# A change to a kernel

A Trainium2 kernel in Tile for eight cores. Each change is traced through the code before it is run; then its result is given, and at the end why.

## The inputs

From the reference program:

~~~python
kernel_name = 'mk_prb_d1_jaxref_r4_26b9dd'
~~~

The reference program's inputs, by name, type and shape, before any split over the cores:

~~~text
L0_attn_x: bfloat16 [2, 2048, 256]
L0_attn_context: bfloat16 [2, 512, 256]
L0_attn_Wqkvu: bfloat16 [1024, 256]
L0_attn_bqkvu: bfloat16 [1024]
L0_attn_Wout: bfloat16 [256, 256]
L0_attn_bout: bfloat16 [256]
L0_attn_theta: bfloat16 [16, 1, 16]
L0_attn_ln_w: bfloat16 [256]
L0_attn_ln_b: bfloat16 [256]
L0_ffn_W_r: bfloat16 [256, 256]
L0_ffn_W_k: bfloat16 [256, 256]
L0_ffn_W_v: bfloat16 [256, 256]
L0_ffn_mu_r: bfloat16 [256]
L0_ffn_mu_k: bfloat16 [256]
~~~

## The kernel

This version passes the check below.

~~~python
import math
import ml_dtypes
import numpy as np
import concourse.bass as bass
from concourse import mybir
from concourse.libnrt import PhysicalAddress, get_dma_mask_from_physical, logical_to_physical_core_id
F32 = mybir.dt.float32
BF = mybir.dt.bfloat16
AF = mybir.ActivationFunctionType
OP = mybir.AluOpType
ET = mybir.EngineType
CORES = ("core_a", "core_b", "hbm")
NC = 8
EPS = 1e-5
TWO_PI = 6.283185
MAGIC = 12582912.0
def input_shard_spec():
    return {
        "L0_attn_x": (None, CORES, None),
        "L0_attn_Wout": (CORES, None),
        "L0_ffn_W_r": (CORES, None),
        "L0_ffn_W_k": (CORES, None),
        "L0_ffn_W_v": (CORES, None),
    }
def _consts():
    p = np.arange(128)
    c = np.zeros((128, 100), np.float32)
    for core in range(1, NC):
        c[:, core * 8 + core - 1] = 1.0
    c[:, 64:68] = (p[:, None] // 32 == np.arange(4)[None, :])
    c[:, 68:100] = ((p[:, None] // 16) % 2 == (np.arange(32)[None, :] // 16))
    return c
def _turns():
    w = np.arange(2048, dtype=np.float64) / (2.0 * math.pi)
    rows = []
    for _ in range(3):
        piece = w.astype(ml_dtypes.bfloat16)
        rows.append(piece)
        w = w - piece.astype(np.float64)
    return np.stack(rows)
def kernel(tc, ins, outs):
    nc = tc.nc
    nc.scalar.preload_act_table_set("silu_and_others")
    cdram = nc.inline_tensor(_consts(), name="cst_f32")
    pdram = nc.inline_tensor(_turns(), name="turns_bf")
    with tc.sbuf_pool(name="cp", bufs=1) as cp, tc.psum_pool(name="ps", bufs=8) as pp, tc.manual_schedule():
        _body(tc, nc, cp, pp, ins, outs[0], cdram, pdram)
def _body(tc, nc, cp, pp, ins, out, cdram, pdram):
    x = ins["L0_attn_x"]
    bq = ins["L0_attn_bqkvu"]
    def psum(dt=F32):
        return pp.tile([128, 512 if dt == F32 else 1024], dt, name="ps", tag="ps")
    def sb(shape, dt, name):
        return cp.tile(shape, dt, name=name)
    xs = [sb([128, 2, 256], BF, f"x{b}") for b in range(2)]
    wkv = sb([128, 4, 256], BF, "wkv")
    wqu = sb([128, 4, 256], BF, "wqu")
    wb = sb([128, 256], BF, "wb")
    cst = sb([128, 100], F32, "cst")
    turns = sb([3, 2048], BF, "turns")
    theta3 = sb([3, 256], BF, "theta3")
    mur = sb([4, 128], BF, "mur")
    pvr = sb([12, 128], BF, "pvr")
    bkr = sb([1, 256], BF, "bkr")
    bvb = sb([128, 256], BF, "bvb")
    boutb = sb([128, 256], BF, "boutb")
    W = ins["L0_attn_Wqkvu"]
    D = nc.sync.dma_start
    D(out=xs[0][:], in_=x[0].rearrange("(t p) d -> p t d", p=128))
    D(out=theta3[:], in_=ins["L0_attn_theta"][:, :, :].flatten().unsqueeze(0).broadcast_to([3, 256]))
    D(out=turns[:], in_=pdram[:, :])
    D(out=xs[1][:], in_=x[1].rearrange("(t p) d -> p t d", p=128))
    D(out=wkv[:], in_=W[256:768, :].rearrange("(r p) d -> p r d", p=128))
    D(out=boutb[:], in_=ins["L0_attn_bout"][:].unsqueeze(0).broadcast_to([128, 256]))
    D(out=bkr[:], in_=bq[256:512].unsqueeze(0))
    D(out=wb[96:128, :], in_=ins["L0_ffn_W_v"][:, :])
    D(out=bvb[:], in_=bq[512:768].unsqueeze(0).broadcast_to([128, 256]))
    D(out=wqu[:, 0:2, :], in_=W[0:256, :].rearrange("(r p) d -> p r d", p=128))
    D(out=wqu[:, 2:4, :], in_=W[768:1024, :].rearrange("(r p) d -> p r d", p=128))
    for i, n in enumerate(("L0_ffn_mu_r", "L0_ffn_mu_k")):
        D(out=mur[2 * i:2 + 2 * i, :], in_=ins[n][:].rearrange("(c p) -> c p", p=128))
    D(out=cst[:], in_=cdram[:, :])
    D(out=pvr[0:8, :], in_=bq[:].rearrange("(c p) -> c p", p=128))
    for i, n in enumerate(("L0_attn_ln_w", "L0_attn_ln_b")):
        D(out=pvr[8 + 2 * i:10 + 2 * i, :], in_=ins[n][:].rearrange("(c p) -> c p", p=128))
    zed = sb([128, 512], BF, "zed")
    nc.vector.memset(zed[:], 0.0)
    ones = sb([1, 128], BF, "ones")
    nc.vector.memset(ones[:], 1.0)
    mhalf = sb([128, 2], F32, "mhalf")
    nc.vector.memset(mhalf[:], -0.5)
    halfpi = sb([128, 1], F32, "halfpi")
    nc.vector.memset(halfpi[:], math.pi / 2)
    magic = sb([128, 1], F32, "magic")
    nc.vector.memset(magic[:], MAGIC)
    ident = sb([128, 128], BF, "ident")
    def fill(n, cols=512):
        w = psum()
        for _ in range(n):
            nc.tensor.matmul(w[:, 0:cols], zed[:, 0:128], zed[:, 0:cols], start=True, stop=True)
    fill(3)
    pid_pe = nc.tensor.partition_id()
    fill(2)
    mask4 = cst[:, 64:68]
    mask2 = cst[:, 68:100]
    wkvT = sb([128, 2, 4, 128], BF, "wkvT")
    wquT = sb([128, 2, 4, 128], BF, "wquT")
    wtb = sb([128, 8, 2, 4, 32], BF, "wtb")
    sall = [sb([128, 8, 130], BF, f"sall{b}") for b in range(2)]
    pieces = [(0, 0, 0, 64), (0, 0, 64, 64), (0, 1, 0, 128), (1, 0, 0, 128), (1, 1, 0, 64), (1, 1, 64, 64)]
    ybig = [sb([pc[3], 7, 256], BF, f"ybig{i}") for i, pc in enumerate(pieces)]
    ym = [sb([128, 2, 256], BF, f"ym{b}") for b in range(2)]
    xnT = [sb([128, 2, 258], BF, f"xnT{b}") for b in range(2)]
    WO, RV, KV, WV = 0, 1, 2, 3
    with tc.collective(
        replica_groups=[list(range(NC))],
        shared_outs=[wtb[:], sall[0][:], sall[1][:]] + [y[:] for y in ybig],
        sems=9,
    ) as cc:
        nc.gpsimd.memset(ident[:], 0.0)
        nc.gpsimd.affine_select(out=ident[:], in_=ident[:], compare_op=OP.not_equal, fill=1.0, base=0, pattern=[[-1, 128]], channel_multiplier=1)
        for i, n in enumerate(("L0_attn_Wout", "L0_ffn_W_r", "L0_ffn_W_k")):
            nc.gpsimd.dma_start(out=wb[32 * i:32 * i + 32, :], in_=ins[n][:, :])
        V, A, P, T = nc.vector, nc.scalar, nc.gpsimd, nc.tensor
        yT = sb([128, 512], F32, "yT")
        ns = sb([128, 512], F32, "ns")
        ab = sb([128, 512], F32, "ab")
        tab = sb([128, 2, 2, 256], BF, "tab")
        tabT = sb([128, 2, 2, 256], BF, "tabT")
        pturn = psum()
        for t in range(2):
            T.matmul(pturn[:, 256 * t:256 * t + 256], turns[:, bass.ds(pid_pe * 256 + 128 * t, 128)], theta3[:], start=True, stop=True)
        A.activation(yT[:], pturn[:], AF.Identity, bias=magic[:])
        def w_t(src, rs=range(4)):
            pw = psum(BF)
            for r in rs:
                for c in range(2):
                    T.transpose(pw[:, 512 * c + 128 * r:512 * c + 128 * r + 128], src[:, r, 128 * c:128 * c + 128], ident[:])
            return pw
        mv1 = [sb([128, 2, 2], F32, f"mv{b}") for b in range(2)]
        rs1 = [sb([128, 2], F32, f"rs{b}") for b in range(2)]
        def stats_a(st, src):
            for t in range(2):
                V.bn_stats(st[:, t, :], src[t])
        def stats_b(st, mv, ve, rs, between=None):
            for t in range(2):
                V.bn_aggr(mv[:, t, :], st[:, t, :])
                if between:
                    next(between)
            V.tensor_scalar(ve[:], mv[:, :, 1], EPS, None, OP.add)
            P.tensor_tensor(rs[:], ve[:], mhalf[:], OP.pow)
        st1 = [sb([128, 2, 6], F32, f"st{b}") for b in range(2)]
        ve1 = [sb([128, 2], F32, f"ve{b}") for b in range(2)]
        def ln_stats_a(b):
            stats_a(st1[b], [xs[b][:, t, :] for t in range(2)])
        def ln_stats_b(b):
            stats_b(st1[b], mv1[b], ve1[b], rs1[b])
        xnl = [sb([128, 2, 256], BF, f"xn{b}") for b in range(2)]
        def ln_apply(b):
            for t in range(2):
                V.tensor_scalar(xnl[b][:, t, :], xs[b][:, t, :], mv1[b][:, t, 0:1], rs1[b][:, t:t + 1], OP.subtract, OP.mult)
        def transposes4(dst, src):
            for t in range(2):
                for c in range(2):
                    T.transpose(dst[:, c, 128 * t:128 * t + 128], src(t, c), ident[:])
        def x_t(b):
            pt = psum(BF)
            ptv = pt[:, 0:512].rearrange("p (c n) -> p c n", c=2)
            transposes4(ptv, lambda t, c: xnl[b][:, t, 128 * c:128 * c + 128])
            return ptv
        sk = [sb([128, 2, 256], BF, f"sk{b}") for b in range(2)]
        vt = [sb([128, 2, 256], BF, f"vt{b}") for b in range(2)]
        kp = [sb([128, 2, 2, 256], BF, f"kp{b}") for b in range(2)]
        msgS = [sb([128, 130], BF, f"msgS{b}") for b in range(2)]
        def kv_bias():
            pks = [psum(), psum()]
            for pk in pks:
                T.matmul(pk[:, 0:256], ones[:], bkr[:], start=True, stop=False)
            return pks, psum()
        def kv_mm(b, pk):
            pks, pv_ = pk
            def lhs(t, c):
                return xnT[b][:, c, 2 + 128 * t:130 + 128 * t]
            for t in range(2):
                for c in range(2):
                    T.matmul(pv_[:, 256 * t:256 * t + 256], lhs(t, c), wkvT[:, c, 2:4, :], start=(c == 0), stop=(c == 1))
            for t in range(2):
                for c in range(2):
                    T.matmul(pks[t][:, 0:256], lhs(t, c), wkvT[:, c, 0:2, :], start=False, stop=(c == 1))
        def kv_act(b, t, pk):
            A.activation(sk[b][:, t, :], pk[0][t][:, 0:256], AF.Silu)
        def kv_v(b, pk):
            V.tensor_tensor(vt[b][:], pk[1][:].rearrange("p (t n) -> p t n", t=2), bvb[:].unsqueeze(1).broadcast_to([128, 2, 256]), OP.add)
        def kv_rot(b, t):
            V.tensor_tensor(kp[b][:, :, t, :], sk[b][:, t, :].unsqueeze(1).broadcast_to([128, 2, 256]), tab[:, :, t, :], OP.mult)
        def s_mm(b):
            pS = psum()
            pSv = pS[:, 0:128].rearrange("p (q n) -> p q n", q=4)
            for t in range(2):
                for q in range(4):
                    c, g = q // 2, q % 2
                    for j in range(4):
                        o = 128 * c + 32 * j
                        T.matmul(
                            pSv[32 * j:32 * j + 32, q, :], kp[b][:, g, t, o:o + 32], vt[b][:, t, o:o + 32],
                            start=(t == 0 and q == 0), stop=(t == 1), skip_group_check=True, tile_position=(0, 32 * j),
                        )
            return pSv
        def s_msg(b, pSv):
            V.tensor_tensor(msgS[b][:, 0:128].rearrange("p (q n) -> p q n", q=4), pSv, mask2.unsqueeze(1).broadcast_to([128, 4, 32]), OP.mult)
        def s_send(b):
            cc.remote_dma_broadcast_einops(sall[b][:], msgS[b][:], remote_sem=cc.sems[1 + b], repeat="R p n -> S p R n")
            cc.wait_inc(cc.sems[1 + b], 16, acquire=[sall[b][:]])
        def proj_t(b, r0):
            ps = [psum(), psum()]
            for m in range(2):
                for c in range(2):
                    T.matmul(ps[m][:, 0:256], wquT[:, c, r0 + m, :], xnT[b][:, c, 2:258], start=(c == 0), stop=(c == 1))
            return ps
        qs = [sb([128, 2, 256], BF, f"qs{b}") for b in range(2)]
        qp = [sb([128, 2, 2, 256], BF, f"qp{b}") for b in range(2)]
        ut = [sb([128, 2, 256], BF, f"ut{b}") for b in range(2)]
        wow = sb([128, 2, 256], BF, "wow")
        wob = sb([128, 2, 256], BF, "wob")
        def q_act(b, ps):
            for m in range(2):
                A.activation(qs[b][:, m, :], ps[m][:, 0:256], AF.Silu, bias=pv[:, m:m + 1])
        def u_act(b, ps):
            for m in range(2):
                A.activation(ut[b][:, m, :], ps[m][:, 0:256], AF.Identity, bias=pv[:, 6 + m:7 + m])
        def wout_scale(i, dst, cs=(0, 1)):
            for c in cs:
                P.tensor_scalar(dst[:, c, :].rearrange("p (r n) -> p r n", r=8), wtb[:, :, c, WO, :], pv[:, 8 + 2 * i + c:9 + 2 * i + c], 1.0, OP.mult, OP.mult)
        dx = [sb([128, 2, 256], BF, f"dx{b}") for b in range(2)]
        mx = [[sb([128, 2, 256], BF, f"mx{b}{w}") for w in range(2)] for b in range(2)]
        mix = [[sb([128, 2, 256], BF, f"mix{b}{w}") for w in range(2)] for b in range(2)]
        def shift_diff(eng, b):
            eng.tensor_tensor(dx[b][:, :, 1:256], xnT[b][:, :, 3:258], xnT[b][:, :, 2:257], OP.subtract)
        def shift_mul(eng, b, w, cs=(0, 1)):
            for c in cs:
                if eng is A:
                    eng.activation(mx[b][w][:, c, 1:256], dx[b][:, c, 1:256], AF.Copy, scale=mu[:, w, c:c + 1])
                elif eng is P:
                    eng.tensor_scalar(mx[b][w][:, c, 1:256], dx[b][:, c, 1:256], mu[:, w, c:c + 1], 1.0, OP.mult, OP.mult)
                else:
                    eng.tensor_scalar(mx[b][w][:, c, 1:256], dx[b][:, c, 1:256], mu[:, w, c:c + 1], None, OP.mult)
        def shift_add(eng, b, w):
            eng.tensor_tensor(mix[b][w][:, :, 1:256], mx[b][w][:, :, 1:256], xnT[b][:, :, 2:257], OP.add)
        def boundary(b):
            tmp = sb([128, 2, 8], F32, f"btmp{b}")
            xp = sb([128, 2], F32, f"xp{b}")
            d0 = sb([128, 2], F32, f"d0{b}")
            m0 = sb([128, 2, 2], F32, f"m0{b}")
            V.tensor_tensor(tmp[:], sall[b][:, :, 128:130].rearrange("p r c -> p c r"), prevm[:].unsqueeze(1).broadcast_to([128, 2, 8]), OP.mult)
            yield
            V.tensor_reduce(xp[:], tmp[:], mybir.AxisListType.X, OP.add)
            yield
            V.tensor_tensor(d0[:], xnT[b][:, :, 2], xp[:], OP.subtract)
            yield
            V.tensor_tensor(m0[:], mu[:], d0[:].unsqueeze(1).broadcast_to([128, 2, 2]), OP.mult)
            yield
            for w in range(2):
                V.tensor_tensor(mix[b][w][:, :, 0], m0[:, w], xp[:], OP.add)
            yield
        def ffn_r(b):
            pr = psum()
            for t in range(2):
                for c in range(2):
                    T.matmul(pr[:, 256 * t:256 * t + 256], mix[b][0][:, c, 128 * t:128 * t + 128], wtb[:, :, c, RV, :], start=(c == 0), stop=(c == 1))
            return pr
        def ffn_k(b):
            pk = psum()
            for m in range(2):
                for c in range(2):
                    for j in range(4):
                        T.matmul(pk[32 * j:32 * j + 32, 256 * m:256 * m + 256], wtb[:, 4 * m + j, c, KV, :], mix[b][1][:, c, :], start=(c == 0), stop=(c == 1), skip_group_check=True, tile_position=(0, 32 * j))
            return pk
        kr = [sb([128, 512], BF, f"kr{b}") for b in range(2)]
        k2 = [sb([128, 2, 256], BF, f"k2{b}") for b in range(2)]
        rt = [sb([128, 512], BF, f"rt{b}") for b in range(2)]
        f = [sb([128, 512], F32, f"f{b}") for b in range(2)]
        def ffn_v(b):
            pw = psum()
            for t in range(2):
                for c in range(2):
                    T.matmul(pw[:, 256 * t:256 * t + 256], k2[b][:, c, 128 * t:128 * t + 128], wtb[:, :, c, WV, :], start=(c == 0), stop=(c == 1))
            return pw
        def s_sum(b):
            ps = psum()
            for r in range(8):
                T.matmul(ps[:, 0:128], ident[:], sall[b][:, r, 0:128], start=(r == 0), stop=(r == 7))
            return ps
        Dd = [sb([128, 4, 4, 32], BF, f"D{b}") for b in range(2)]
        def expand(b, ps):
            V.tensor_tensor(
                Dd[b][:], ps[:, 0:128].rearrange("p (q n) -> p q n", q=4).unsqueeze(2).broadcast_to([128, 4, 4, 32]),
                mask4.unsqueeze(1).unsqueeze(3).broadcast_to([128, 4, 4, 32]), OP.mult)
        def out_mm(b):
            pos = []
            for t in range(2):
                po = psum()
                for c in range(2):
                    for g in range(2):
                        T.matmul(po[:, 128 * c:128 * c + 128], qp[b][:, g, c, 128 * t:128 * t + 128], Dd[b][:, 2 * c + g].rearrange("p j n -> p (j n)"), start=(g == 0), stop=(g == 1))
                pos.append(po)
            return pos
        mv2 = [sb([128, 2, 2], F32, f"mv2{b}") for b in range(2)]
        rs2 = [sb([128, 2], F32, f"rs2{b}") for b in range(2)]
        on = [sb([128, 2, 256], BF, f"on{b}") for b in range(2)]
        z = [sb([128, 2, 256], BF, f"z{b}") for b in range(2)]
        def out_stats(b, pos, between=None):
            st = sb([128, 2, 6], F32, f"st2{b}")
            stats_a(st, [po[:, 0:256] for po in pos])
            if between:
                next(between)
            stats_b(st, mv2[b], sb([128, 2], F32, f"ve2{b}"), rs2[b], between)
        nmr = [sb([128, 2], F32, f"nmr{b}") for b in range(2)]
        def out_shift(b, ts):
            for t in ts:
                V.tensor_scalar(nmr[b][:, t:t + 1], mv2[b][:, t, 0:1], rs2[b][:, t:t + 1], -1.0, OP.mult, OP.mult)
        def out_norm(b, t, pos, eng):
            if eng is A:
                A.activation(on[b][:, t, :], pos[t][:, 0:256], AF.Identity, scale=rs2[b][:, t:t + 1], bias=nmr[b][:, t:t + 1])
            else:
                V.tensor_scalar(on[b][:, t, :], pos[t][:, 0:256], mv2[b][:, t, 0:1], rs2[b][:, t:t + 1], OP.subtract, OP.mult)
        def out_t(b, ts):
            pt = psum(BF)
            for t in ts:
                for c in range(2):
                    T.transpose(pt[:, 256 * t + 128 * c:256 * t + 128 * c + 128], on[b][:, t, 128 * c:128 * c + 128], ident[:])
            return pt
        def out_gate(b, t, pt):
            V.tensor_tensor(z[b][:, :, 128 * t:128 * t + 128], pt[:, 256 * t:256 * t + 256].rearrange("p (c n) -> p c n", c=2), ut[b][:, :, 128 * t:128 * t + 128], OP.mult)
        xb = [sb([128, 2, 256], BF, f"xb{b}") for b in range(2)]
        def x_bias(b):
            P.tensor_tensor(xb[b][:], xs[b][:], boutb[:].unsqueeze(1).broadcast_to([128, 2, 256]), OP.add)
        def residual_x(b, ts):
            pz = psum()
            sl = slice(256 * ts[0], 256 * ts[-1] + 256)
            T.matmul(pz[:, sl], ident[:], xb[b][:].rearrange("p t n -> p (t n)")[:, sl], start=True, stop=False, skip_group_check=True)
            return pz
        def residual_u(b, ts, pz):
            for t in ts:
                for c in range(2):
                    T.matmul(pz[:, 256 * t:256 * t + 256], ut[b][:, c, 128 * t:128 * t + 128], wob[:, c, :], start=False, stop=False, skip_group_check=True)
        def out_proj(b, t, pz):
            for c in range(2):
                T.matmul(pz[:, 256 * t:256 * t + 256], z[b][:, c, 128 * t:128 * t + 128], wow[:, c, :], start=False, stop=(c == 1), skip_group_check=True)
        def result(b, t, pz):
            V.tensor_tensor(ym[b][:, t, :], pz[:, 256 * t:256 * t + 256], f[b][:, 256 * t:256 * t + 256], OP.add)
        def square(b):
            A.activation(k2[b][:].rearrange("p c n -> p (c n)"), kr[b][:], AF.Square)
        def ffn_f(b, pw, t):
            sl = slice(256 * t, 256 * t + 256)
            V.scalar_tensor_tensor(f[b][:, sl], rt[b][:, sl], 1.0, pw[:, sl], OP.add, OP.mult)
        def send():
            for arm in tc.SwitchCoreId([ET.Pool, ET.SP], n=512):
                r = arm.logical % 8
                first = arm.logical - r
                phys = [logical_to_physical_core_id(first + k, arm.node_id_4, trn_type="TRN2") for k in range(8)]
                pa = PhysicalAddress.from_phys(phys[0])
                masks = [get_dma_mask_from_physical(p, phys[0]) for p in phys]
                total = sum(bin(m).count("1") for m in masks[1:])
                if r:
                    for i, (b, t, p0, n) in enumerate(pieces):
                        cc.remote_dma(ybig[i][:, r - 1, :], ym[b][p0:p0 + n, t, :], remote_sem=cc.sems[3 + i], pid=pa.pnc, routing_id=pa.rid, dma_engine_mask=masks[r])
                else:
                    rows = [out[b].rearrange("(r t p) d -> t p r d", p=128, t=2) for b in range(2)]
                    for i, (b, t, p0, n) in enumerate(pieces):
                        if i in (0, 4):
                            nc.sync.dma_start(out=out[b, 0:256].rearrange("(t p) d -> p t d", p=128), in_=ym[b][:])
                        cc.wait_inc(cc.sems[3 + i], total, acquire=[ybig[i][:]])
                        nc.sync.dma_start(out=rows[b][t, p0:p0 + n, 1:8], in_=ybig[i][:])
        pv = sb([128, 12], F32, "pv")
        mu = sb([128, 2, 2], F32, "mu")
        msgB = sb([128, 2, 4, 32], BF, "msgB")
        prevm = sb([128, 8], F32, "prevm")
        def xn1(t):
            V.tensor_scalar(xnl[1][:, t, :], xs[1][:, t, :], mv1[1][:, t, 0:1], rs1[1][:, t:t + 1], OP.subtract, OP.mult)
        ln_stats_a(0)
        ln_stats_b(0)
        ln_stats_a(1)
        pid_pool = P.partition_id()
        x_bias(0)
        fill(2)
        pwv = w_t(wkv, (2, 3))
        pwk = w_t(wkv, (0, 1))
        ln_apply(0)
        V.scalar_tensor_tensor(ns[:], yT[:], MAGIC, pturn[:], OP.subtract, OP.subtract)
        def wkv_half(copy, r, p):
            copy(wkvT[:, :, r:r + 2, :], p[:].rearrange("p (c r n) -> p c r n", c=2, r=4)[:, :, r:r + 2, :])
        wkv_half(A.copy, 2, pwv)
        wkv_half(A.copy, 0, pwk)
        ptx = x_t(0)
        pB = psum(BF)
        for c in range(2):
            T.transpose(pB[:, 128 * c:128 * c + 128], wb[:, 128 * c:128 * c + 128], ident[:])
        pBv = pB[:, 0:256].rearrange("p (c w n) -> p c w n", c=2, w=4)
        pkb = kv_bias()
        V.bn_aggr(mv1[1][:, 0, :], st1[1][:, 0, :])
        V.tensor_copy(xnT[0][:, :, 2:258], ptx)
        V.bn_aggr(mv1[1][:, 1, :], st1[1][:, 1, :])
        V.tensor_scalar(ab[:].bitcast(mybir.dt.uint32), ns[:].bitcast(mybir.dt.uint32), 0x7FFFFFFF, None, OP.bitwise_and)
        V.tensor_scalar(ve1[1][:], mv1[1][:, :, 1], EPS, None, OP.add)
        P.tensor_tensor(rs1[1][:], ve1[1][:], mhalf[:], OP.pow)
        V.tensor_copy(msgB[:], pBv)
        cc.remote_dma_broadcast_einops(wtb[:], msgB[:], remote_sem=cc.sems[0], repeat="R p c w n -> S p R c w n")
        cc.wait_inc(cc.sems[0], 16, acquire=[wtb[:]])
        shift_diff(P, 0)
        A.activation(tab[:, 1].rearrange("p t n -> p (t n)"), ns[:], AF.Sin, scale=-TWO_PI)
        kv_mm(0, pkb)
        A.activation(tab[:, 0].rearrange("p t n -> p (t n)"), ab[:], AF.Sin, scale=-TWO_PI, bias=halfpi[:])
        kv_act(0, 0, pkb)
        kv_act(0, 1, pkb)
        P.tensor_copy(prevm[:], cst[:, bass.ds(pid_pool * 8, 8)])
        x_bias(1)
        pw2 = w_t(wqu)
        pt2 = psum(BF)
        for g in (1, 0):
            ptv = pt2[:, 512 * g:512 * g + 512].rearrange("p (c n) -> p c n", c=2)
            transposes4(ptv, lambda t, c: tab[:, g, t, 128 * c:128 * c + 128])
        pM = psum(BF)
        T.transpose(pM[:, 0:4], mur[:, :], ident[0:4, 0:4])
        A.copy(msgS[0][:, 128:130], xnT[0][:, :, 257])
        kv_v(0, pkb)
        xn1(0)
        kv_rot(0, 0)
        kv_rot(0, 1)
        A.copy(mu[:], pM[:, 0:4].rearrange("p (w c) -> p w c", w=2))
        A.copy(wquT[:].rearrange("p c r n -> p (c r n)"), pw2[:])
        pS = s_mm(0)
        xn1(1)
        s_msg(0, pS)
        s_send(0)
        shift_mul(P, 0, 1)
        shift_add(P, 0, 1)
        ptx = x_t(1)
        A.copy(tabT[:].rearrange("p g c n -> p (g c n)"), pt2[:])
        pkb = kv_bias()
        V.tensor_copy(xnT[1][:, :, 2:258], ptx)
        kv_mm(1, pkb)
        shift_diff(V, 1)
        pP = psum(BF)
        T.transpose(pP[:, 0:12], pvr[:, :], ident[0:12, 0:12])
        pq = proj_t(0, 0)
        A.copy(msgS[1][:, 128:130], xnT[1][:, :, 257])
        kv_act(1, 0, pkb)
        kv_act(1, 1, pkb)
        A.copy(pv[:], pP[:, 0:12])
        q_act(0, pq)
        bd0 = boundary(0)
        kv_v(1, pkb)
        kv_rot(1, 0)
        next(bd0)
        kv_rot(1, 1)
        next(bd0)
        wout_scale(1, wob, (0,))
        P.tensor_tensor(qp[0][:, 0], qs[0][:], tabT[:, 0], OP.mult)
        psum0 = s_sum(0)
        pS = s_mm(1)
        shift_mul(V, 1, 1, (0,))
        next(bd0)
        expand(0, psum0)
        pu = proj_t(0, 2)
        s_msg(1, pS)
        s_send(1)
        wout_scale(1, wob, (1,))
        shift_mul(P, 0, 0)
        u_act(0, pu)
        next(bd0)
        V.tensor_tensor(qp[0][:, 1], qs[0][:], tabT[:, 1], OP.mult)
        next(bd0)
        pq = proj_t(1, 0)
        pos = out_mm(0)
        q_act(1, pq)
        pu1 = proj_t(1, 2)
        u_act(1, pu1)
        pkf = ffn_k(0)
        A.activation(kr[0][:], pkf[:], AF.Relu, scale=math.sqrt(0.5))
        square(0)
        psum1 = s_sum(1)
        bd1 = boundary(1)
        st2 = [sb([128, 2, 6], F32, f"st2{b}") for b in range(2)]
        ve2 = [sb([128, 2], F32, f"ve2{b}") for b in range(2)]
        def aggr(b, t):
            V.bn_aggr(mv2[b][:, t, :], st2[b][:, t, :])
        def rstd(b):
            V.tensor_scalar(ve2[b][:], mv2[b][:, :, 1], EPS, None, OP.add)
            P.tensor_tensor(rs2[b][:], ve2[b][:], mhalf[:], OP.pow)
        shift_mul(V, 1, 1, (1,))
        stats_a(st2[0], [po[:, 0:256] for po in pos])
        aggr(0, 0)
        shift_add(V, 1, 1)
        aggr(0, 1)
        wout_scale(0, wow, (0,))
        next(bd1)
        rstd(0)
        shift_add(V, 0, 0)
        next(bd1)
        V.tensor_tensor(qp[1][:], qs[1][:].unsqueeze(1).broadcast_to([128, 2, 2, 256]), tabT[:], OP.mult)
        next(bd1)
        out_shift(0, (0, 1))
        expand(1, psum1)
        next(bd1)
        wout_scale(0, wow, (1,))
        shift_mul(P, 1, 0)
        shift_add(P, 1, 0)
        pr = ffn_r(0)
        pz = [residual_x(0, (0,)), residual_x(0, (1,))]
        out_norm(0, 0, pos, A)
        out_norm(0, 1, pos, A)
        A.activation(rt[0][:], pr[:], AF.Tanh, scale=0.5)
        pw = ffn_v(0)
        pt0 = out_t(0, (0,))
        pos1 = out_mm(1)
        pt1 = out_t(0, (1,))
        residual_u(0, (0,), pz[0])
        next(bd1)
        out_gate(0, 0, pt0)
        V.bn_stats(st2[1][:, 0, :], pos1[0][:, 0:256])
        out_gate(0, 1, pt1)
        V.bn_stats(st2[1][:, 1, :], pos1[1][:, 0:256])
        out_proj(0, 0, pz[0])
        pkf = ffn_k(1)
        A.activation(kr[1][:], pkf[:], AF.Relu, scale=math.sqrt(0.5))
        square(1)
        residual_u(0, (1,), pz[1])
        out_proj(0, 1, pz[1])
        aggr(1, 0)
        aggr(1, 1)
        ffn_f(0, pw, 0)
        rstd(1)
        result(0, 0, pz[0])
        ffn_f(0, pw, 1)
        result(0, 1, pz[1])
        out_shift(1, (1,))
        pr = ffn_r(1)
        A.activation(rt[1][:], pr[:], AF.Tanh, scale=0.5)
        pz0 = residual_x(1, (0,))
        pz1 = residual_x(1, (1,))
        pw = ffn_v(1)
        out_norm(1, 0, pos1, V)
        out_norm(1, 1, pos1, A)
        residual_u(1, (0,), pz0)
        pt0 = out_t(1, (0,))
        pt1 = out_t(1, (1,))
        ffn_f(1, pw, 0)
        out_gate(1, 0, pt0)
        out_gate(1, 1, pt1)
        out_proj(1, 0, pz0)
        residual_u(1, (1,), pz1)
        out_proj(1, 1, pz1)
        ffn_f(1, pw, 1)
        result(1, 0, pz0)
        result(1, 1, pz1)
        send()
~~~

## The check

Each version is built for the chip and then run in the instruction-level simulator with its race detector on. The run must end, and the outputs must be finite and agree with the reference within bounds. A version can fail by a data race, a semaphore race, a deadlock, NaN or inf, wrong values, a read of memory that it has not written, or a refusal by the build. The simulator fills memory that was never written with NaN and refuses most reads of bytes that still belong to an earlier tile. Tile gives a tile its slot at its first write; tiles of one tag take their slots in the order in which the code first writes them, while other ready work may be reordered; a deadlock over slots is found when the kernel is built.

## Change 1, to the kernel above

~~~diff
--- before.py
+++ after.py
@@ -107,7 +107,7 @@
     wquT = sb([128, 2, 4, 128], BF, "wquT")
     wtb = sb([128, 8, 2, 4, 32], BF, "wtb")
     sall = [sb([128, 8, 130], BF, f"sall{b}") for b in range(2)]
-    pieces = [(0, 0, 0, 64), (0, 0, 64, 64), (0, 1, 0, 128), (1, 0, 0, 128), (1, 1, 0, 64), (1, 1, 64, 64)]
+    pieces = [(0, 0, 0, 64), (0, 0, 64, 64), (0, 1, 0, 128)] + [(1, t, 64 * h, 64) for t in range(2) for h in range(2)]
     ybig = [sb([pc[3], 7, 256], BF, f"ybig{i}") for i, pc in enumerate(pieces)]
     ym = [sb([128, 2, 256], BF, f"ym{b}") for b in range(2)]
     xnT = [sb([128, 2, 258], BF, f"xnT{b}") for b in range(2)]
@@ -115,7 +115,7 @@
     with tc.collective(
         replica_groups=[list(range(NC))],
         shared_outs=[wtb[:], sall[0][:], sall[1][:]] + [y[:] for y in ybig],
-        sems=9,
+        sems=10,
     ) as cc:
         nc.gpsimd.memset(ident[:], 0.0)
         nc.gpsimd.affine_select(out=ident[:], in_=ident[:], compare_op=OP.not_equal, fill=1.0, base=0, pattern=[[-1, 128]], channel_multiplier=1)
@@ -367,7 +367,7 @@
                 else:
                     rows = [out[b].rearrange("(r t p) d -> t p r d", p=128, t=2) for b in range(2)]
                     for i, (b, t, p0, n) in enumerate(pieces):
-                        if i in (0, 4):
+                        if i in (0, 3):
                             nc.sync.dma_start(out=out[b, 0:256].rearrange("(t p) d -> p t d", p=128), in_=ym[b][:])
                         cc.wait_inc(cc.sems[3 + i], total, acquire=[ybig[i][:]])
                         nc.sync.dma_start(out=rows[b][t, p0:p0 + n, 1:8], in_=ybig[i][:])
@@ -514,16 +514,16 @@
         pt0 = out_t(0, (0,))
         pos1 = out_mm(1)
         pt1 = out_t(0, (1,))
+        next(bd1)
+        pkf = ffn_k(1)
+        A.activation(kr[1][:], pkf[:], AF.Relu, scale=math.sqrt(0.5))
+        square(1)
         residual_u(0, (0,), pz[0])
-        next(bd1)
         out_gate(0, 0, pt0)
         V.bn_stats(st2[1][:, 0, :], pos1[0][:, 0:256])
         out_gate(0, 1, pt1)
         V.bn_stats(st2[1][:, 1, :], pos1[1][:, 0:256])
         out_proj(0, 0, pz[0])
-        pkf = ffn_k(1)
-        A.activation(kr[1][:], pkf[:], AF.Relu, scale=math.sqrt(0.5))
-        square(1)
         residual_u(0, (1,), pz[1])
         out_proj(0, 1, pz[1])
         aggr(1, 0)
@@ -532,25 +532,25 @@
         rstd(1)
         result(0, 0, pz[0])
         ffn_f(0, pw, 1)
-        result(0, 1, pz[1])
         out_shift(1, (1,))
         pr = ffn_r(1)
         A.activation(rt[1][:], pr[:], AF.Tanh, scale=0.5)
+        pw = ffn_v(1)
         pz0 = residual_x(1, (0,))
+        out_norm(1, 0, pos1, V)
+        result(0, 1, pz[1])
         pz1 = residual_x(1, (1,))
-        pw = ffn_v(1)
-        out_norm(1, 0, pos1, V)
         out_norm(1, 1, pos1, A)
+        pt0 = out_t(1, (0,))
         residual_u(1, (0,), pz0)
-        pt0 = out_t(1, (0,))
         pt1 = out_t(1, (1,))
+        out_gate(1, 0, pt0)
         ffn_f(1, pw, 0)
-        out_gate(1, 0, pt0)
         out_gate(1, 1, pt1)
         out_proj(1, 0, pz0)
         residual_u(1, (1,), pz1)
         out_proj(1, 1, pz1)
+        result(1, 0, pz0)
         ffn_f(1, pw, 1)
-        result(1, 0, pz0)
         result(1, 1, pz1)
         send()
~~~

### Trace

1. Hunks in order.
   - `pieces`: `(1, 0, 0, 128)` becomes two 64-row pieces, so 7 entries; `ybig` grows to 7 tiles and `shared_outs` to 10.
   - `sems=9` becomes 10.
   - `if i in (0, 4)` becomes `(0, 3)`: SP's store of `ym[1]`.
   - `next(bd1)`, `ffn_k(1)`, Relu and `square(1)` move ahead of `residual_u(0, (0,), pz[0])`; tag `ps`, `mix[1]`, `kr[1]`, `k2[1]`.
   - The tail moves `result(0, 1)`, `ffn_v(1)`, `residual_x`, `out_t`, `out_gate`, `ffn_f` and `result(1, 0)`; tag `ps`, `ym`, `f`, `on`, `z`.

2. Pieces. The comprehension runs t outer and h inner: i=3 (1,0,0,64), i=4 (1,0,64,64), i=5 (1,1,0,64), i=6 (1,1,64,64). The first trip sends `ym[0][0:64, 0]`, trip 4 sends `ym[1][64:128, 0]` into `ybig[4][:, r-1, :]` of 64 partitions, and the last sends `ym[1][64:128, 1]`. Both sides are 64 by 256. The receiver's `rows[b][t, p0:p0 + n, 1:8]` is 64 by 7 by 256, matching `ybig[i][:]`. Rows 0 to 127 of (1,0) are covered once by trips 3 and 4.

3. Is any semaphore index out of range or shared? `cc.sems[3 + i]` runs 3 to 9, and ten exist. Indices 0, 1 and 2 serve the weights and `sall`. Each of 3 to 9 gets one `remote_dma` from each of seven senders, with `masks[r]`; the wait is for `total`, the sum of bit counts of `masks[1:]`. One wait per semaphore, met only by the full sum.

4. Does the `(0, 3)` store still cover both batches? i=0 has b=0 and i=3 is the first with b=1, so `out[0, 0:256]` and `out[1, 0:256]` are each stored once. At i=3 SP must have all of `ym[1]`, which local VectorE writes finish without anything from SP. The senders do not depend on core 0's output store, so the earlier placement can only delay. The new `ybig` tile adds 7·256·2 = 3584 bytes per partition, and the large tiles together remain far below the roughly 208 KiB that the Trainium skill's SBUF page gives as usable.

5. Is `mix[1][1]` complete before the moved `ffn_k(1)`? `boundary` has five yields. Calls to `next(bd1)` follow `wout_scale(0, wow, (0,))`, `shift_add(V, 0, 0)`, the `qp[1]` product and `expand(1, psum1)`: four. The fifth writes `mix[b][w][:, :, 0]`, and it still precedes `ffn_k(1)`. Columns 1 to 255 come from `shift_add(V, 1, 1)`, earlier. Both writers are seen before the read is traced, so the dependency is a true read after write.

6. Does `ffn_k(1)` get a bank? Number tiles from `pr`=0, `pz[0]`=1, `pz[1]`=2, `pw`=3, `pt0`=4, `pos1`=5 and 6, `pt1`=7. The new `pkf` is 8, as in first-write order before. Tiles 1 to 7 are still live, because the gates now come later; that is seven, and `pkf` makes eight of eight. It needs tile 0 (`pr`) gone: its reader is `A.activation(rt[0][:], pr[:], AF.Tanh...)`, earlier on ScalarE and needing only `ffn_r(0)`. The banks of `pos` were freed by the two `out_norm(0, ...)` calls. It fits exactly.

7. Tail slots: `pr`=9, `pw`=10, `pz0`=11, `pz1`=12, `pt0`=13, `pt1`=14. If slots rotate, `pw`=10 inherits `pz[1]`, whose last reader `result(0, 1, pz[1])` now comes later in the text. Is that a cycle? VectorE runs `ffn_f(0, pw, 1)`, `out_shift`, `out_norm(1, 0, pos1, V)`, `result(0, 1)`. Those need `pos1`, `rs2[1]`, and `out_proj(0, 1)`, all issued on TensorE before `ffn_v(1)`. So TensorE stalls and VectorE advances. With any free slot, only `pz[1]`, two `pos1` and the current tiles are live. If slots rotate, tile 13 takes `pos1[0]`, freed by `out_norm(1, 0)`; 14 takes `pos1[1]`, freed by `out_norm(1, 1, pos1, A)`; both precede and need no later matmul.

8. Rebound names: `ffn_f(0, pw, 1)` precedes `pw = ffn_v(1)`; the `pt0`/`pt1` gates of batch 0 precede their rebinding. `k2[1]` is squared before `ffn_v(1)`. `pz[1]` is untouched until `result(0, 1)` reads it.

9. Final handshake: `out_gate(1, 0)` needs `out_t`, which needs `out_norm(1, 0)`, earlier. `result(1, 0)` needs `out_proj(1, 0)`, which needs that gate, and `ffn_f(1, pw, 0)`, earlier. `ffn_f(1, pw, 1)` precedes `result(1, 1)`. Each accumulation in `pz0` and `pz1` has its own bank, so the `first_mm` zero region described on the Trainium skill's PSUM page clears no other group. No cycle appears.

10. Weighing: the riskiest access is `ffn_k(1)` taking the eighth bank with both gates pending; the earlier Tanh read of `pr` closes it. The delayed `result(0, 1)` is closed by VectorE's independence from `ffn_v(1)`. The forecast is a pass.

Verdict before the run: it passes the check (chance of passing: 93 in 100).

### Result

The version passed the check.

## Why change 1 passed

A near version read memory that it had not written, or went out of bounds:

~~~text
concourse.bass_interp.WorkerFailure: Worker process crashed during simulation: 1 (exit code 1), 2 (exit code 1), 3 (exit code 1), 4 (exit code 1), 5 (exit code 1), 6 (exit code 1), 7 (exit code 1), 8 (exit code 1)
Worker 1 raised RuntimeError: Attempt to read data for sbuf tensor mix11_223 (id: 81) accessed memory that's partially uninitialized
(The other workers' errors are in this exception's `raised`, and on stderr.)
~~~

From that version to this one:

~~~diff
--- before.py
+++ after.py
@@ -515,9 +515,9 @@
         pos1 = out_mm(1)
         pt1 = out_t(0, (1,))
+        next(bd1)
         pkf = ffn_k(1)
         A.activation(kr[1][:], pkf[:], AF.Relu, scale=math.sqrt(0.5))
         square(1)
         residual_u(0, (0,), pz[0])
-        next(bd1)
         out_gate(0, 0, pt0)
         V.bn_stats(st2[1][:, 0, :], pos1[0][:, 0:256])
~~~

The place that could most easily have broken is the moved `ffn_k(1)`. Its moving operand is `mix[b][1][:, c, :]`, all 256 columns. `shift_add(V, 1, 1)` writes only columns 1 to 255. Column 0 is written by `V.tensor_tensor(mix[b][w][:, :, 0], m0[:, w], xp[:], OP.add)`, in the fifth and last stage of `boundary(1)`.

Four `next(bd1)` calls stand earlier, the last after `expand(1, psum1)`, so the fifth must be traced before `ffn_k(1)`. This version has `next(bd1)` directly before `pkf = ffn_k(1)`; the kernel before the change had it earlier still relative to that call.

The near version differs only by placing that call after `residual_u(0, (0,), pz[0])`, hence after `ffn_k(1)`. The matmul is then traced before column 0 has a writer, and no dependency on a later write can protect it. The message names `mix11_223`, which is `mix[1][1]` by `f"mix{b}{w}"`, and calls it "partially uninitialized"; that fits 255 written columns and one missing, in each of the two c halves. The message names no reading instruction, but `ffn_k(1)` is the only place in the code that reads `mix[1][1]`.

The deciding rule comes from the code and the message: every column that a matmul's moving operand covers must be written, in code order, before that matmul.

On a chip. No chip run of this version is shown, and a pass in the simulator leaves that open.

The trace in hindsight. The forecast was right, and step 5 decided it: it counts five stages, four earlier calls, and the fifth before `ffn_k(1)`, which is what the near run confirms. Step 7 has one false phrase: "all issued on TensorE before `ffn_v(1)`" includes `rs2[1]`, which is written by `P.tensor_tensor(rs2[b][:], ...)` on Pool in `rstd(1)`; it is still traced before `ffn_v(1)`, so the conclusion stands. The counts in steps 1 to 4 and 6 hold on recounting: 7 pieces, indices 3 to 9, 3584 bytes, eight banks with `pr` released. The pass settles the slot question of steps 6 and 7 for this build. Step 10 ranked the eighth bank first, while the near run failed at column 0.

To carry over. When a matmul is moved up past steps of a Python generator, count the `next` calls before its new place and check that the stage writing the boundary column has already run.
